# A change to a kernel

A Trainium2 kernel in raw Bass. Each change is traced through the code before it is run; then its result is given, and at the end why.

## The inputs

From the reference program:

~~~python
kernel_name = 'mk_gps_d2_gnn_r8_7fe35a'
~~~

The reference program's inputs, by name, type and shape:

~~~text
x: float32 [6250, 256]
src: int32 [100000]
dst: int32 [100000]
L0_gnn_w11: float32 [256, 256]
L0_gnn_b11: float32 [256]
L0_gnn_w12: float32 [256, 256]
L0_gnn_b12: float32 [256]
L0_gnn_w21: float32 [256, 256]
L0_gnn_b21: float32 [256]
L0_gnn_w22: float32 [256, 256]
L0_gnn_b22: float32 [256]
L0_mix_wq: float32 [256, 256]
L0_mix_wk: float32 [256, 256]
L0_mix_wv: float32 [256, 256]
L0_mix_wo: float32 [256, 256]
L0_mix_bo: float32 [256]
L0_mix_ln_k_g: float32 [64]
L0_mix_ln_k_b: float32 [64]
L0_mix_ln_v_g: float32 [64]
L0_mix_ln_v_b: float32 [64]
L0_ffn_weight: float32 [256, 256]
L0_ffn_bias: float32 [256]
L1_gnn_W: float32 [256, 64]
L1_gnn_Wl: float32 [4, 64]
L1_gnn_Wr: float32 [4, 64]
L1_gnn_b: float32 [64]
L1_mix_w_norm1: float32 [256]
L1_mix_w_qkv: float32 [256, 768]
L1_mix_w_out: float32 [256, 256]
L1_mix_b_out: float32 [256]
L1_mix_w_norm2: float32 [256]
L1_ffn_gamma: float32 [256]
L1_ffn_beta: float32 [256]
L1_ffn_Wr: float32 [256, 8]
L1_ffn_br: float32 [8]
L1_ffn_W1: float32 [8, 256, 512]
L1_ffn_b1: float32 [8, 512]
L1_ffn_W2: float32 [8, 512, 256]
L1_ffn_b2: float32 [8, 256]
~~~

## The kernel

This version passes the check below. Parts that the changes do not touch are left out, as marked.

~~~python
from contextlib import ExitStack
import concourse.bass as bass
from concourse import mybir
P = 128
# ... lines 5 to 10 stand in the diff
LANES = 125
COLS = E // LANES
CH = 10
CT = CH * TILES
BITS = 13
NOWHERE = (1 << BITS) - 1
SLOT_TILES = ((E + TILES * (P - 1)) // P + 7) // 8 * 8
SC = (SLOT_TILES + P - 1) // P
AW = 260
GW = 68
EXPERTS, HID = 8, 512
EX_TILES = ((2 * N + EXPERTS * (P - 1)) // P + 1) // 2 * 2
RING = 8
F32 = mybir.dt.float32
I32 = mybir.dt.int32
BF16 = mybir.dt.bfloat16
ALU = mybir.AluOpType
ACT = mybir.ActivationFunctionType
PE, DVE = mybir.EngineType.PE, mybir.EngineType.DVE
X_AXIS = mybir.AxisListType.X
class Stage:
    def __init__(self, nc, name):
        self.nc, self.name, self.ctx, self.taken = nc, name, ExitStack(), []
# ... lines 34 to 39 left out
    def sb(self, name, shape, dt=F32):
        return self.ctx.enter_context(self.nc.sbuf_tensor(f"{self.name}_{name}", shape, dt))
# ... lines 42 to 70 left out
def skewed(eng, behind, step):
    first = 2 + behind + behind % 2
    for i in range(-1, first):
        step(i, i % 2)
    with eng.Fori(first // 2, (TILES - 1) // 2) as q:
# ... lines 76 to 84 left out
    return i * 8 + (16 - 8 * s)
def dma_count_before(i, s):
    return i * 8 - 8 * s
def held(eng, turns):
    eng.sem_inc(turns, 1)
def cols(t, start, width):
    return t[:, bass.ds(start, width)]
def bins_of_round(nc, m, engine, r):
    return nc.values_load_multi_w_load_instructions(m.bin_row[0:1, bass.ds(r * RING, RING)], engines=(engine,),
                                                    min_val=0, max_val=TILES - 1,
                                                    skip_runtime_bounds_check_because="bins are clamped on the chip")[1]
def row_to_all(ap, parts=P):
    return ap.partition_broadcast(parts)
def stage_load(nc, m):
    with Stage(nc, "load") as st:
        nat = [st.sb(f"nat{k}", [P, 2, D]) for k in range(4)]
        gWs = st.sb("gWs", [P, 2, 64])
# ... lines 102 to 108 stand in the diff
        turned, copied = st.sem("turned"), st.sem("copied")
        pads, pads_out, next_set = st.sem("pads"), st.sem("pads_out"), st.sem("next_set")
        block = st.block()
        chunks = lambda w: w.rearrange("(c p) n -> p c n", p=P)
        count = [0]
        @block.sync
        def _(sp):
            def load(to, frm, **kw):
                sp.dma_start(to, frm, **kw).then_inc(loaded, 16)
                count[0] += 16
            load(src_i[:, :], m.src.rearrange("(p c) -> p c", p=LANES))
            load(dst_i[:, :], m.dst.rearrange("(p c) -> p c", p=LANES))
            sp.wait_ge(next_set, 1)
            load(m.next_i[0:LANES - 1, :], m.dst[COLS:E].rearrange("(p c) -> p c", c=COLS)[:, 0:1], allow_slow_non_contiguous=True)
            for k, w in enumerate((m.wk, m.wv, m.wo, m.fw)):
                load(nat[k][:, :, :], chunks(w))
            load(gWlr[0:4, :], m.gWr)
# ... lines 126 to 129 left out
            for to, frm in ((m.b11s, m.b11), (m.b21s, m.b21)):
                load(to[:, :], frm.rearrange("(c p) -> p c", p=P), allow_slow_non_contiguous=True)
            for to, frm in ((m.b12r, m.b12), (m.b22r, m.b22), (m.bor, m.bo), (m.fbr, m.fb), (m.gammar, m.gamma),
                            (m.betar, m.beta), (m.gbr, m.gb), (m.rbr, m.rb)):
                load(to[:, :], row_to_all(frm))
            for half in range(2):
                lo = 64 * half
                load(m.kgp[lo:lo + 64, :], m.kg.rearrange("(p a) -> p a", a=1))
                load(m.kbp[lo:lo + 64, :], m.kb.rearrange("(p a) -> p a", a=1))
                load(m.vgr[:, lo:lo + 64], row_to_all(m.vg))
                load(m.vbr[:, lo:lo + 64], row_to_all(m.vb))
            whole = (TILES - 1) * P
            for g in range(4):
                sp.dma_start(m.X[:, g * 12 * D:(g + 1) * 12 * D].rearrange("p (i d) -> p i d", d=D),
                             m.x[g * 12 * P:(g + 1) * 12 * P, :].rearrange("(i p) d -> p i d", p=P)).then_inc(x_in, 16)
            sp.wait_ge(x_clear, 1)
            sp.dma_start(m.X[0:TAIL, (TILES - 1) * D:TILES * D], m.x[whole:N, :]).then_inc(x_in, 16)
# ... lines 147 to 153 stand in the diff
        def _(pool):
            nc.gpsimd.memset(m.next_i[:, :], NOWHERE).then_inc(next_set, 1)
            nc.gpsimd.memset(m.X[:, (TILES - 1) * D:TILES * D], 0.0).then_inc(x_clear, 1)
            for t, v in ((m.ident, 0.0), (m.tri, 1.0), (m.ones, 1.0), (m.zeros, 0.0), (m.mask64, 1.0), (m.mask32, 1.0)):
# ... lines 158 to 163 stand in the diff
            nc.gpsimd.affine_select(out=m.tri[:, :], in_=m.tri[:, :], compare_op=ALU.is_ge, fill=0.0, base=-1,
                                    pattern=[[1, P]], channel_multiplier=-1)
            for t, w in ((m.mask64, 64), (m.mask32, 32)):
                v = t[:, :].rearrange("p (g j) -> p g j", j=w)
                nc.gpsimd.affine_select(out=v, in_=v, compare_op=ALU.is_ge, fill=0.0, base=0,
                                        pattern=[[-w, P // w], [0, w]], channel_multiplier=1)
                pool.drain()
                nc.gpsimd.affine_select(out=v, in_=v, compare_op=ALU.is_ge, fill=0.0, base=w - 1,
                                        pattern=[[w, P // w], [0, w]], channel_multiplier=-1)
            nc.gpsimd.iota(m.iota_row[:, :], [[1, P]], base=0, channel_multiplier=0, allow_small_or_imprecise_dtypes=True)
            nc.gpsimd.iota(m.slot_no[:, :], [[P, SC]], base=0, channel_multiplier=1, allow_small_or_imprecise_dtypes=True)
            pool.drain().then_inc(consts, 1)
        @block.tensor
        def _(pe):
            pe.wait_ge(consts, 1)
            pe.wait_ge(loaded, count[0])
            for k in range(4):
# ... lines 181 to 185 left out
            pe.wait_ge(copied, 1)
# ... lines 187 to 190 left out
            pe.wait_ge(copied, 2)
# ... lines 192 to 195 left out
        def _(act):
            act.wait_ge(consts, 1)
            nc.scalar.copy(m.tri_bf[:, :], m.tri[:, :])
            nc.scalar.copy(m.ident_bf[:, :], m.ident[:, :])
            nc.scalar.copy(m.ones_bf[:, :], m.ones[:, :])
            nc.scalar.copy(m.zeros_bf[:, :], m.zeros[:, 0:512])
            nc.scalar.activation(m.rest_bf[:, :], m.tri[:, :], ACT.Copy, bias=1.0, scale=-1.0)
            act.wait_ge(turned, 1)
            for k, (t, at) in enumerate(((m.wkvT, 0), (m.wkvT, D), (m.woT, 0), (m.fT, 0))):
                nc.scalar.copy(t[:, :, at:at + D], ps[k][:, :].rearrange("p (c n) -> p c n", c=2))
            act.drain().then_inc(copied, 1)
            act.wait_ge(turned, 2)
            nc.scalar.copy(gWT[:, :], ps[0][0:64, 0:D])
            nc.scalar.copy(gWlrT[:, :], ps[1][0:64, 0:8])
            nc.scalar.copy(m.gcat[:, :, 0:64], gWs[:, :, :])
            act.drain().then_inc(copied, 1)
            act.wait_ge(turned, 3)
            nc.scalar.copy(m.gcat[:, :, 64:72], ps[2][:, 0:16].rearrange("p (c n) -> p c n", c=2))
# ... lines 214 to 222 stand in the diff
        a, b = st.sb("a", [P, TILES]), st.sb("b", [P, TILES])
        var_done, root_done = st.sem("var_done"), st.sem("root_done")
        sent = st.sems("sent")
        block = st.block()
        if columns:
            @block.gpsimd
            def _(pool):
                send_columns(nc, m, pool, sent, *columns)
        @block.vector
        def _(v):
            flat = parts[:, :, :].rearrange("p i s -> p (i s)")
            with v.Fori(0, TILES // 7) as q:
                for k in range(7):
                    nc.vector.bn_stats(flat[:, bass.ds(q * 42 + k * 6, 6)], cols(m.X, q * (7 * D) + k * D, D))
            v.drain()
            f = lambda k: parts[:, :, k]
            nc.vector.tensor_tensor(a[:, :], f(1), f(4), ALU.add)
# ... lines 240 to 416 left out
def bin_tables(nc, m, st, v, t, hist, base, off_i, bin_f, bin_i, bin_out):
# ... lines 418 to 427 left out
    nc.vector.tensor_copy(base[:, :, :].rearrange("p c b -> p (c b)"), hist[:, 0:CT])
    v.drain()
    nc.vector.tensor_reduce(tot[:, :], base[:, :, :].rearrange("p c b -> p b c"), X_AXIS, ALU.add)
# ... lines 431 to 438 left out
    for j in range(CH):
        nc.vector.tensor_copy(spare[:, :], base[:, j, :])
        v.drain()
        nc.vector.tensor_copy(base[:, j, :], below[:, :])
# ... lines 443 to 449 left out
    nc.vector.tensor_scalar(ti[:, :], ti[:, :], 7, None, ALU.logical_shift_right)
# ... lines 451 to 459 left out
    over = lambda t: t.unsqueeze(1).broadcast_to([P, SC, TILES])
# ... lines 461 to 475 left out
    nc.vector.tensor_scalar(off[:, :], off[:, :], float(E), None, ALU.min)
# ... lines 477 to 479 left out
def one_hot_of_chunk(nc, m, to, c, key):
    bins = m.iota_row[0:LANES, 0:TILES].unsqueeze(1).broadcast_to([LANES, CH, TILES])
    k = cols(key, c * CH, CH).unsqueeze(2).broadcast_to([LANES, CH, TILES])
    return nc.vector.tensor_tensor(to[:, :, :], k, bins, ALU.is_equal)
class Ranking:
    def __init__(self, nc, m, st, key, base, run):
        self.nc, self.m, self.key, self.base, self.run = nc, m, key, base, run
        self.oh = [st.sb(f"rank_oh{s}", [LANES, CH, TILES], BF16) for s in range(2)]
        self.at = st.sb("at", [LANES, CH, TILES])
        self.oh_made, self.before, self.counted, self.after = (
            st.sem(s) for s in ("oh_made", "before", "counted", "after"))
    def flat(self, t):
        return t[:, :, :].rearrange("p c b -> p (c b)")
    def pe_sum(self, weights, rhs, start=False, stop=False):
        return self.nc.tensor.matmul(self.run[:, 0:CT], weights[0:LANES, :], rhs, start=start, stop=stop, skip_group_check=True)
    def pe_begin(self, pe, turns):
        self.pe_sum(self.m.ones_bf, self.m.zeros_bf[0:LANES, 0:CT], start=True)
# ... lines 497 to 505 left out
    def pe_end(self):
        self.pe_sum(self.m.ones_bf, self.m.zeros_bf[0:LANES, 0:CT], stop=True)
    def dve_one_hot(self, v, turns, c, s):
# ... lines 509 to 511 left out
        one_hot_of_chunk(self.nc, self.m, self.oh[s], c, self.key).then_inc(self.oh_made, 1)
    def dve_read(self, v, turns, c):
        v.wait_ge(self.before, c + 1)
        held(v, turns)
        self.nc.vector.tensor_tensor(self.flat(self.at), self.run[0:LANES, 0:CT], self.flat(self.base)[0:LANES, :],
                                     ALU.add).then_inc(self.counted, 1)
    def dve_rank(self, v, c, s):
        v.drain()
        self.nc.vector.tensor_tensor(self.flat(self.at), self.flat(self.at), self.flat(self.oh[s]), ALU.mult)
        v.drain()
        self.nc.vector.tensor_reduce(cols(self.key, c * CH, CH), self.at[:, :, :], X_AXIS, ALU.add)
        v.drain()
class Scatter:
    def __init__(self, nc, m, st, which):
        self.nc, self.m, self.which = nc, m, which
        self.idx, self.pay = st.sb("lanes_idx", [LANES, 2, 8], I32), st.sb("lanes_pay", [LANES, 2, 8], I32)
        self.copied, self.sent, self.turns = st.sem("copied"), st.sems("sent"), st.sem("turns_sc")
    def columns(self, pool, first, count):
        def batch(c, s):
# ... lines 531 to 538 stand in the diff
                pool.indirect_dma_start(self.m.edges[self.which].rearrange("(e a) -> e a", a=1),
                                        bass.IndirectOffsetOnAxis(ap=self.idx[:, s, k:k + 1], axis=0),
                                        self.pay[:, s, k:k + 1], None).then_inc(self.sent[s], 16)
        in_twos(pool, count // 8, batch)
        for s in range(2):
            pool.wait_ge(self.sent[s], count * 8)
def send_columns(nc, m, pool, sent, first, count):
    edges = m.edges[1].rearrange("(e a) -> e a", a=1)
    for g in range(count // 8):
        if g >= 2:
            pool.wait_ge(sent[g % 2], g // 2 * 128)
        for j in range(first + g * 8, first + g * 8 + 8):
            pool.indirect_dma_start(edges, bass.IndirectOffsetOnAxis(ap=m.rank_i[:, j:j + 1], axis=0),
                                    m.packed[:, j:j + 1], None).then_inc(sent[g % 2], 16)
    for g in range(max(count // 8 - 2, 0), count // 8):
        pool.wait_ge(sent[g % 2], (g // 2 + 1) * 128)
def stage_begin(nc, m):
    with Stage(nc, "begin") as st:
        CHUNKS, DVE_RING, POOL_RING, KEEP = COLS // CH, 3, 3, 4
        key = st.sb("key", [LANES, COLS])
        base = st.sb("base", [P, CH, TILES])
        off_i, bin_f = st.sb("off_i", [P, SC], I32), st.sb("bin_f", [P, SC])
        bin_i = [st.sb(f"bin_i{k}", [P, SC], I32) for k in range(2)]
        oh = [[st.sb(f"oh{w}{k}", [LANES, CH, TILES], BF16) for k in range(n)] for w, n in ((0, DVE_RING), (1, POOL_RING))]
        tables = (*(st.sb(n, [P, TILES]) for n in ("tot", "a", "b", "start", "below")), st.sb("ti", [P, TILES], I32),
                  st.sb("off", [P, SC]), st.sb("cmp", [P, SC, TILES]))
        raw, part = (st.sb(n, [P, SC, P], I32) for n in ("raw", "part"))
        loc, nbr = (st.sb(n, [P, SC, P]) for n in ("loc", "nbr"))
        key_i = part[:, :, :].rearrange("p c n -> p (c n)")[0:LANES, 0:COLS]
        down = nbr[:, :, :].rearrange("p c n -> p (c n)")[0:LANES, 0:COLS - 1]
        wrong, bin_f2 = st.sb("wrong", [LANES, 4]), st.sb("bin_f2", [P, SC])
        parts = st.sb("parts", [P, TILES, 6])
        va, vb = st.sb("va", [P, TILES]), st.sb("vb", [P, TILES])
        xn, rx, xt = (st.sb(n, [P, w, D]) for n, w in (("xn", KEEP), ("rx", 2), ("xt", 2)))
        hist, tr = [st.ps(f"hist{k}") for k in range(2)], [st.ps(f"tr{k}") for k in range(4)]
        pt = [st.ps(f"pt{k}") for k in range(2)]
        ranking, scatter = Ranking(nc, m, st, key, base, tr[0]), Scatter(nc, m, st, 0)
        (src_keys, apart, oh0_made, oh0_used, oh1_made, oh1_used, hist0_done, hist1_done, wrong_made, wrong_sum, known, ranked, off_made,
         slots_ready, slots_turned, var_done, root_done, xn_made, xn_turned, rx_made, xt_made) = (st.sem(n) for n in (
             "src_keys", "apart", "oh0_made", "oh0_used", "oh1_made", "oh1_used", "hist0_done", "hist1_done", "wrong_made", "wrong_sum",
             "known", "ranked", "off_made", "slots_ready", "slots_turned", "var_done", "root_done", "xn_made", "xn_turned",
             "rx_made", "xt_made"))
        as_is, bin_out, bin_stored, bin_in, sorted_in = (st.sem(n) for n in ("as_is", "bin_out", "bin_stored", "bin_in", "sorted_in"))
        out_rx, out_xt = st.sems("out_rx"), st.sems("out_xt")
        t_v, t_t = st.sem("turns_v"), st.sem("turns_t")
        block = st.block()
        flat = lambda t: t[:, :, :].rearrange("p c b -> p (c b)")
# ... lines 586 to 596 stand in the diff
            for c in range(CHUNKS):
                if c >= DVE_RING:
                    v.wait_ge(oh0_used, c - DVE_RING + 1)
                one_hot_of_chunk(nc, m, oh[0][c % DVE_RING], c, key).then_inc(oh0_made, 1)
            nc.vector.tensor_scalar(m.next_i[:, :], m.next_i[:, :], 7, None, ALU.logical_shift_right)
            nc.vector.tensor_tensor(down, key[:, 0:COLS - 1], key[:, 1:COLS], ALU.is_gt)
            v.drain()
            nc.vector.tensor_copy(wrong[:, 0:1], m.next_i[:, :])
            nc.vector.tensor_reduce(wrong[:, 1:2], down, X_AXIS, ALU.add)
            v.drain()
            nc.vector.tensor_tensor(wrong[:, 2:3], key[:, COLS - 1:COLS], wrong[:, 0:1], ALU.is_gt)
            v.drain()
            nc.vector.tensor_tensor(wrong[:, 3:4], wrong[:, 1:2], wrong[:, 2:3], ALU.add).then_inc(wrong_made, 1)
            v.wait_ge(hist0_done, 1)
            v.wait_ge(wrong_sum, 1)
            bin_tables(nc, m, st, v, tables, hist[0], base, off_i, bin_f, bin_i[0], bin_out)
            nc.vector.tensor_scalar(va[0:1, 0:1], hist[0][0:1, CT:CT + 1], 1.0, None, ALU.min)
            v.drain()
            nc.vector.tensor_copy(m.unsorted[:, :], va[0:1, 0:1])
            v.drain().then_inc(known, 1)
            v.wait_ge(known, 1)
            with v.If(v.value_load(m.unsorted[0:1, 0:1], min_val=0, max_val=1) != 0):
                ranking.dve_one_hot(v, t_v, 0, 0)
                def chunk(c, s):
                    ranking.dve_read(v, t_v, c)
                    ranking.dve_rank(v, c, s)
                    if not (isinstance(c, int) and c == CHUNKS - 1):
                        ranking.dve_one_hot(v, t_v, c + 1, 1 - s)
                chunk(0, 0)
                chunk(1, 1)
                with v.Fori(1, CHUNKS // 2 - 1) as q:
                    chunk(q * 2, 0)
# ... lines 629 to 635 stand in the diff
                nc.vector.bn_stats(parts[:, i, :], m.X[:, i * D:(i + 1) * D])
            v.drain()
            f = lambda k: parts[:, :, k]
            nc.vector.tensor_tensor(va[:, :], f(1), f(4), ALU.add)
            nc.vector.tensor_tensor(vb[:, :], f(1), f(4), ALU.subtract)
            nc.vector.tensor_tensor(m.rms_out[:, :], f(2), f(5), ALU.add)
            v.drain()
            nc.vector.tensor_scalar(m.mean[:, :], va[:, :], 0.5, None, ALU.mult)
            nc.vector.scalar_tensor_tensor(out=vb[:, :], in0=vb[:, :], scalar=0.25, in1=vb[:, :], op0=ALU.mult, op1=ALU.mult)
            v.drain()
            nc.vector.scalar_tensor_tensor(out=vb[:, :], in0=m.rms_out[:, :], scalar=1.0 / D, in1=vb[:, :], op0=ALU.mult, op1=ALU.add)
            v.drain()
            nc.vector.tensor_scalar(va[:, :], vb[:, :], 1e-5, None, ALU.add)
            v.drain().then_inc(var_done, 1)
            v.wait_ge(sorted_in, 16 * SC)
            nc.vector.tensor_scalar(part[:, :, :], raw[:, :, :], NOWHERE, None, ALU.bitwise_and)
            v.drain()
            nc.vector.tensor_copy(loc[:, :, :], part[:, :, :])
            v.drain()
            nc.vector.tensor_scalar(part[:, :, :], raw[:, :, :], BITS, None, ALU.logical_shift_right)
# ... lines 656 to 677 left out
            bin_tables(nc, m, st, v, tables, hist[1], m.base, m.off_i, m.bin_f, bin_i[1], bin_out)
        @block.gpsimd
        def _(pool):
            pool.wait_ge(src_keys, 1)
            bins = m.iota_row[0:LANES, 0:TILES].unsqueeze(1).broadcast_to([LANES, CH, TILES])
            for c in range(CHUNKS):
                if c == IF_AT:
                    pool.wait_ge(as_is, 16)
                    pool.wait_ge(known, 1)
                    with pool.If(pool.value_load(m.unsorted[0:1, 0:1], min_val=0, max_val=1) != 0):
                        pool.wait_ge(ranked, 1)
                        scatter.columns(pool, 0, COLS)
                    pool.wait_ge(off_made, 1)
                    for k in range(SC):
                        pool.indirect_dma_start(raw[:, k, :], None, m.edges[0].rearrange("(r c) -> r c", c=P),
# ... lines 693 to 695 left out
                keys = m.key[:, c * CH:(c + 1) * CH].unsqueeze(2).broadcast_to([LANES, CH, TILES])
                nc.gpsimd.tensor_tensor(oh[1][c % POOL_RING][:, :, :], keys, bins, ALU.subtract).then_inc(apart, 1)
        @block.tensor
        def _(pe):
            def open_sum(which):
                nc.tensor.matmul(hist[which][:, 0:CT], m.ones_bf[0:LANES, :], m.zeros_bf[0:LANES, 0:CT], start=True, stop=False,
                                 skip_group_check=True)
            def close_sum(which):
                return nc.tensor.matmul(hist[which][:, 0:CT], m.ones_bf[0:LANES, :], m.zeros_bf[0:LANES, 0:CT], start=False,
                                        stop=True, skip_group_check=True)
            def add_dst(c):
                pe.wait_ge(oh0_made, c + 1)
                nc.tensor.matmul(hist[0][:, 0:CT], m.ones_bf[0:LANES, :], flat(oh[0][c % DVE_RING]), start=False, stop=False,
                                 skip_group_check=True).then_inc(oh0_used, 1)
            def add_src(c):
                pe.wait_ge(oh1_made, c + 1)
                nc.tensor.matmul(hist[1][:, 0:CT], m.ones_bf[0:LANES, :], flat(oh[1][c % POOL_RING]), start=False, stop=False,
# ... lines 713 to 721 left out
            nc.tensor.matmul(hist[0][:, CT:CT + 1], m.ones[0:LANES, :], wrong[:, 3:4], start=True, stop=True).then_inc(wrong_sum, 1)
# ... lines 723 to 757 left out
        def _(act):
            def one_hot(c):
# ... lines 760 to 763 left out
                nc.scalar.activation(d, d, ACT.Relu, bias=m.ones[0:LANES, 0:1], scale=-1.0).then_inc(oh1_made, 1)
            for c in range(IF_AT + 6):
                one_hot(c)
            act.wait_ge(var_done, 1)
            nc.scalar.activation(m.rms_out[:, :], va[:, :], ACT.Sqrt).then_inc(root_done, 1)
            for i in range(TILES):
                act.wait_ge(xn_made, i + 1)
                if i >= 2:
                    act.wait_ge(out_rx[i % 2], i // 2 * 16)
                nc.scalar.activation(rx[:, i % 2, :], xn[:, i % KEEP, :], ACT.Relu).then_inc(rx_made, 1)
                act.wait_ge(xn_turned, i + 1)
                if i >= 2:
                    act.wait_ge(out_xt[i % 2], i // 2 * 16)
                nc.scalar.copy(xt[:, i % 2, :], pt[i % 2][:, 0:D]).then_inc(xt_made, 1)
                if i % 2 == 1 and IF_AT + 6 + i // 2 < CHUNKS:
                    one_hot(IF_AT + 6 + i // 2)
        @block.sync
        def _(sp):
            def bins_out(which):
                sp.wait_ge(bin_out, which + 1)
# ... lines 784 to 790 stand in the diff
            for i in range(TILES):
                sp.wait_ge(rx_made, i + 1)
                sp.dma_start(m.relu_xn_table[i * P:(i + 1) * P, :], rx[:, i % 2, :]).then_inc(out_rx[i % 2], 16)
                sp.wait_ge(xt_made, i + 1)
                sp.dma_start(m.xnT[i * P:(i + 1) * P, :], xt[:, i % 2, :]).then_inc(out_xt[i % 2], 16)
            for k in range(2):
                sp.wait_ge(out_rx[k], 16 * ((TILES + 1 - k) // 2))
                sp.wait_ge(out_xt[k], 16 * ((TILES + 1 - k) // 2))
            sp.wait_ge(bin_in, 16)
            bins_out(1)
def stage_slots(nc, m, which):
    with Stage(nc, f"slots{which}") as st:
        raw = st.sb("raw", [P, SC, P], I32)
        part = st.sb("part", [P, SC, P], I32)
        loc, nbr = st.sb("loc", [P, SC, P]), st.sb("nbr", [P, SC, P])
        bin_f2 = st.sb("bin_f2", [P, SC])
        pt = [st.ps(f"pt{k}") for k in range(4)]
        sorted_in, slots_ready, turned, bin_in = (st.sem(s) for s in ("sorted_in", "slots_ready", "turned", "bin_in"))
        block = st.block()
        @block.gpsimd
        def _(pool):
            for c in range(SC):
                pool.indirect_dma_start(raw[:, c, :], None, m.edges[which].rearrange("(r c) -> r c", c=P),
# ... lines 814 to 820 left out
        def _(v):
            nc.vector.tensor_scalar(bin_f2[:, :], m.bin_f[:, :], -float(P), None, ALU.mult)
            v.wait_ge(sorted_in, 16 * SC)
            shift, keep = (ALU.logical_shift_right, BITS), (ALU.bitwise_and, NOWHERE)
# ... lines 825 to 846 left out
def stage_conv(nc, m, name, table, rank_sources, sum_keys):
    with Stage(nc, name) as st:
        NB, DEEP = 4, 4
        msg = st.sb("msg", [P, DEEP * RING, D])
        S = st.sb("S", [P, 2, RING, P])
        ps = [st.ps(f"ps{k}") for k in range(NB)]
        ranking = Ranking(nc, m, st, m.key, m.base, st.ps("run")) if rank_sources else None
# ... lines 854 to 859 left out
        ROUNDS, CHUNKS = SLOT_TILES // RING, COLS // CH
        def in_rounds(eng, body):
            def four(q, ranked=True, keyed=4):
                for h in range(DEEP):
                    r = q * DEEP + h
                    body(r, h, r if rank_sources and ranked else None,
# ... lines 866 to 897 left out
        def _(act):
# ... lines 899 to 905 left out
            def one_hots(r, h):
# ... lines 907 to 909 left out
                for k in range(RING):
                    nc.scalar.activation(S[:, h, k, :], m.iota_row[:, :], ACT.Square, bias=cols(m.LOC, r * RING + k, 1), scale=-1.0)
# ... lines 912 to 923 left out
        def _(v):
            def tile(r, h, chunk, keys):
# ... lines 926 to 930 left out
                    kv.dve_norm(v, tv, keys - 1)
                starts = [v.snap(b * AW) for b in bins_of_round(nc, m, DVE, r)]
                for k in range(RING):
                    v.drain()
                    v.wait_ge(summed, r * RING + k + 1)
                    acc = cols(m.ACC, starts[k], D)
                    nc.vector.tensor_tensor(acc, acc, ps[k % NB][:, 0:D], ALU.add).then_inc(added, 1)
                if keys is not None and h % 2 == 1:
                    kv.dve_center(v, tv, keys)
                if chunk is not None:
                    ranking.dve_rank(v, r, h % 2)
            if sum_keys:
                nc.vector.memset(kv.vn[:, :, :], 1.0)
            if rank_sources:
                ranking.dve_one_hot(v, tv, 0, 0)
            in_rounds(v, tile)
            if sum_keys:
# ... lines 948 to 954 stand in the diff
                pe.wait_ge(got[h], landed(r, h))
                pe.wait_ge(got_last[h], last_landed(r, h))
                pe.wait_ge(s_made, r + 1)
                held(pe, tt)
                for k in range(RING):
                    if k % 2 == 0 and (k >= NB or not (isinstance(r, int) and r == 0)):
                        pe.wait_ge(added, r * RING + k - 2)
                        held(pe, tt)
                    nc.tensor.matmul(ps[k % NB][:, 0:D], S[:, h % 2, k, :], msg[:, h * RING + k, :], start=True,
                                     stop=True).then_inc(summed, 1)
                if keys is not None and h % 2 == 0:
                    if not (isinstance(keys, int) and keys == 0):
                        kv.pe_sums(pe, tt, keys - 1)
                    kv.pe_project(pe, tt, keys)
                if chunk is not None:
                    ranking.pe_rest(pe, tt, r, h % 2)
                if chunk is not None and not last_chunk(r):
# ... lines 972 to 982 left out
def stage_mlp(nc, m, name, w1, b1, w2, b2, last, columns):
    with Stage(nc, name) as st:
# ... lines 985 to 996 left out
        def _(act):
            def first(i, s):
# ... lines 999 to 1001 left out
                nc.scalar.copy(hs[s][:, :], cols(m.ACC, i * AW, D)).then_inc(taken, 1)
            def tile(i, s, rows):
                if isinstance(i, int) and i == 0:
                    first(0, 0)
                if not (isinstance(i, int) and i == TILES - 1):
                    first(i + 1, 1 - s)
# ... lines 1008 to 1063 left out
        def _(v):
            def tile(i, s, rows):
# ... lines 1066 to 1070 left out
                if not last:
                    v.drain()
                    nc.vector.tensor_scalar(a[s][:, :], b[s][:, :], 0.0, None, ALU.max).then_inc(out_made, 1)
                    nc.vector.tensor_scalar(cols(m.ACC, i * AW, D), b[s][:, :], 0.0, None, ALU.max)
# ... lines 1075 to 1077 left out
                x = cols(m.X, i * D, D)
# ... lines 1079 to 1114 left out
def stage_ffn(nc, m, columns):
    with Stage(nc, "ffn") as st:
# ... lines 1117 to 1127 left out
        def _(v):
            def norm(i, s):
# ... lines 1130 to 1132 left out
                nc.vector.tensor_scalar(xn[s][:, :], cols(m.X, i * D, D), cols(m.mean, i, 1), cols(m.rstd, i, 1),
                                        ALU.subtract, ALU.mult).then_inc(xn_made, 1)
            def added(i, s):
# ... lines 1136 to 1139 left out
                x = cols(m.X, i * D, D)
# ... lines 1141 to 1179 left out
def stage_attn_kv(nc, m, columns):
    W2 = P + 1
    with Stage(nc, "akv") as st:
# ... lines 1183 to 1196 left out
        def _(v):
# ... lines 1198 to 1200 left out
            def norm(i, s):
# ... lines 1202 to 1204 left out
                nc.vector.tensor_scalar(xr[s][:, :], cols(m.X, i * D, D), cols(m.mean, i, 1), cols(m.rms_in, i, 1),
# ... lines 1206 to 1232 left out
        def _(act):
# ... lines 1234 to 1241 left out
            def tile(i, s, rows):
# ... lines 1243 to 1251 left out
                nc.scalar.activation(g[s][:, :], pg[s][:, 0:72], ACT.Copy, scale=cols(m.rms_out, i, 1)).then_inc(g_made, 1)
                nc.scalar.activation(cols(m.EL, i * 4, 4), pg[s][:, 68:72], ACT.Copy, scale=cols(m.rms_out, i, 1))
# ... lines 1254 to 1319 left out
def stage_attn_q(nc, m, columns):
    with Stage(nc, "aq") as st:
# ... lines 1322 to 1412 left out
        def _(v):
# ... lines 1414 to 1419 left out
            def queries(i, s):
# ... lines 1421 to 1426 left out
                nc.vector.tensor_scalar(cols(m.ACC, i * AW, D), cols(m.X, i * D, D), cols(m.mean, i, 1), cols(m.rstd, i, 1),
                                        ALU.subtract, ALU.mult)
            def divided(i, s):
# ... lines 1430 to 1437 left out
                acc = cols(m.ACC, i * AW, D)
# ... lines 1439 to 1445 left out
            def out_added(i, s):
                v.wait_ge(out_ps, i + 1)
                held(v, tv)
                acc = cols(m.ACC, i * AW, D)
# ... lines 1450 to 1460 left out
def stage_attn_add(nc, m, columns):
    with Stage(nc, "aadd") as st:
# ... lines 1463 to 1472 left out
        def _(v):
            with v.Fori(0, TILES // 7) as q:
                for k in range(7):
                    nc.vector.bn_stats(parts[:, bass.ds(q * 42 + k * 6, 6)], cols(m.ACC, q * (7 * AW) + k * AW, D))
# ... lines 1477 to 1490 left out
            def tile(i, s, rows):
                h, x = cols(m.ACC, i * AW, D), cols(m.X, i * D, D)
                nc.vector.tensor_tensor(t[s][:, :], h, m.mw2r[:, :], ALU.mult)
                v.drain()
                nc.vector.scalar_tensor_tensor(out=t[s][:, :], in0=t[s][:, :], scalar=cols(r, i, 1), in1=h, op0=ALU.mult, op1=ALU.add)
# ... lines 1496 to 1502 left out
def stage_gat(nc, m):
    with Stage(nc, "gat") as st:
# ... lines 1505 to 1507 left out
        S = st.sb("S", [P, 2, RING, P])
# ... lines 1509 to 1551 left out
        def _(act):
            def one_hots(r, h):
# ... lines 1554 to 1556 left out
                for k in range(RING):
                    nc.scalar.activation(SB[:, h, k, :], m.iota_row[:, :], ACT.Square, bias=cols(m.LOC, r * RING + k, 1), scale=-1.0)
# ... lines 1559 to 1585 left out
        def _(pe):
# ... lines 1587 to 1596 left out
            def step(r, h):
# ... lines 1598 to 1610 left out
                if there(r + 3):
# ... lines 1612 to 1615 left out
                    for j in range(RING):
                        mm = nc.tensor.matmul(pel[half][:, j * 12:j * 12 + 12], ST[:, half, j, :],
                                              cols(el3[:, :, :, :].rearrange("p i c q -> p (i c q)"), starts[j], 12),
# ... lines 1619 to 1625 left out
        def _(v):
# ... lines 1627 to 1638 left out
            def add(r, h, k, start):
# ... lines 1640 to 1642 left out
                acc = cols(m.ACC, start, AW)
# ... lines 1644 to 1837 left out
def stage_route(nc, m):
    with Stage(nc, "route") as st:
# ... lines 1840 to 1845 left out
        ni = st.sb("ni", [P, EXPERTS], I32)
# ... lines 1847 to 1849 left out
        diff, powed, oh_made, counted = (st.sem(n) for n in ("diff", "powed", "oh_made", "counted"))
        block = st.block()
        f = lambda t: t[:, :, :].rearrange("p i e -> p (i e)")
        over = lambda t: t.unsqueeze(2).broadcast_to(T8)
        exps = m.iota_row[:, 0:EXPERTS].unsqueeze(1).broadcast_to(T8)
        @block.vector
        def _(v):
# ... lines 1857 to 1903 left out
            nc.vector.tensor_scalar(ni[:, :], ni[:, :], 7, None, ALU.logical_shift_right)
# ... lines 1905 to 1942 left out
def stage_dispatch(nc, m):
    with Stage(nc, "dispatch") as st:
        xm = [st.sb(f"xm{s}", [P, D]) for s in range(4)]
        at = [st.sb(f"at{s}", [P, 2], I32) for s in range(4)]
# ... lines 1947 to 1968 left out
        def _(act):
            def tile(i, s, rows):
# ... lines 1971 to 1973 left out
                nc.scalar.copy(at[s][:, 0:1], cols(m.pos_i[:, 0, :], i, 1))
                nc.scalar.copy(at[s][:, 1:2], cols(m.pos_i[:, 1, :], i, 1))
# ... lines 1976 to 1989 left out
def stage_experts(nc, m):
    with Stage(nc, "experts") as st:
# ... lines 1992 to 1999 left out
        first = lambda t: isinstance(t, int) and t == 0
        def experts_of(engine, t):
            lo, n = (t, 1) if first(t) else (t - 1, 2)
# ... lines 2003 to 2025 left out
        def _(pe):
# ... lines 2027 to 2034 left out
            def third(t, s, e):
# ... lines 2036 to 2039 left out
                for c in range(4):
                    mm = nc.tensor.matmul(po[s][:, 0:D], ht[s][:, c * P:c * P + P], cols(m.W2E, e * (4 * D) + c * D, D),
                                          start=(c == 0), stop=(c == 3))
                mm.then_inc(y_ps, 1)
            def tile(t, s):
# ... lines 2045 to 2052 left out
                if not first(t):
# ... lines 2054 to 2058 left out
                for c in range(2):
                    mm = nc.tensor.matmul(ph[s][:, :], xt[s][:, c * P:c * P + P], cols(m.W1E, e * (2 * HID) + c * HID, HID),
                                          start=(c == 0), stop=(c == 1))
                mm.then_inc(h_ps, 1)
                if not first(t):
# ... lines 2064 to 2068 left out
        def _(act):
# ... lines 2070 to 2075 left out
            def tile(t, s):
# ... lines 2077 to 2081 left out
                if not first(t):
# ... lines 2083 to 2091 left out
        def _(v):
            def out(t, s, e):
# ... lines 2094 to 2097 left out
                nc.vector.tensor_tensor(y[s][:, :], po[s][:, 0:D], cols(m.B2E, e * D, D), ALU.add).then_inc(y_made, 1)
            def tile(t, s):
# ... lines 2100 to 2104 left out
                nc.vector.tensor_tensor(hb[s][:, :], ph[s][:, :], cols(m.B1E, e * HID, HID), ALU.add).then_inc(hb_made, 1)
                if not first(t):
# ... lines 2107 to 2109 left out
def stage_combine(nc, m):
    with Stage(nc, "combine") as st:
        y1, y2, o = ([st.sb(f"{n}{s}", [P, D]) for s in range(4)] for n in ("y1", "y2", "o"))
        at = [st.sb(f"at{s}", [P, 2], I32) for s in range(4)]
# ... lines 2114 to 2117 left out
        def _(act):
            def tile(i, s, rows):
# ... lines 2120 to 2122 left out
                nc.scalar.copy(at[s][:, 0:1], cols(m.pos_i[:, 0, :], i, 1))
                nc.scalar.copy(at[s][:, 1:2], cols(m.pos_i[:, 1, :], i, 1))
# ... lines 2125 to 2148 left out
                nc.vector.scalar_tensor_tensor(out=o[s][0:rows, :], in0=y2[s][0:rows, :], scalar=m.gate[0:rows, 1, bass.ds(i, 1)],
                                               in1=y1[s][0:rows, :], op0=ALU.mult, op1=ALU.add).then_inc(out_made, 1)
            over_tiles_by_four(v, tile)
        @block.sync
        def _(sp):
            def tile(i, s, rows):
                sp.wait_ge(out_made, i + 1)
                held(sp, ts)
                sp.dma_start(m.out[bass.ds(i * P, rows), :], o[s][0:rows, :]).then_inc(stored[s], 16)
            over_tiles_by_four(sp, tile)
            for s in range(4):
                sp.wait_ge(stored[s], 16 * ((TILES + 3 - s) // 4))
class Memory:
    pass
def stages_before_attention(nc, m, dense):
    def sb(name, shape, dt=F32):
        return dense.enter_context(nc.sbuf_tensor(name, shape, dt))
# ... lines 2166 to 2172 stand in the diff
    m.wqs, m.woT, m.fT, m.w11s, m.w12s, m.w21s, m.w22s, m.mixM = (
        sb(n, [P, 2, D]) for n in ("wqs", "woT", "fT", "w11s", "w12s", "w21s", "w22s", "mixM"))
    m.wkvT = sb("wkvT", [P, 2, 2 * D])
    m.kv_sum, m.v_sum = sb("kv_sum", [P, 2 * (P + 1)]), sb("v_sum", [P, 2 * (P + 1)])
    m.gcat = sb("gcat", [P, 2, 72])
    m.b11s, m.b21s = (sb(n, [P, 2]) for n in ("b11s", "b21s"))
    m.b12r, m.b22r, m.bor, m.fbr = (sb(n, [P, D]) for n in ("b12r", "b22r", "bor", "fbr"))
    m.kgp, m.kbp = sb("kgp", [P, 1]), sb("kbp", [P, 1])
    m.vgr, m.vbr = sb("vgr", [P, P]), sb("vbr", [P, P])
    stage_load(nc, m)
    stage_begin(nc, m)
    stage_conv(nc, m, "conv1", m.relu_xn_table, True, False)
    stage_mlp(nc, m, "mlp1", m.w11s, m.b11s, m.w12s, m.b12r, False, (0, 136))
    stage_conv(nc, m, "conv2", m.conv1_table, False, True)
    m.wqkvs = sb("wqkvs", [P, 2, 3 * D])
    m.wouts = sb("wouts", [P, 2, D])
    m.boutr, m.mw2r = (sb(n, [P, D]) for n in ("boutr", "mw2r"))
    stage_mix(nc, m, (136, 8))
    stage_mlp(nc, m, "mlp2", m.w21s, m.b21s, m.w22s, m.b22r, True, (144, 144))
    stage_stats(nc, m, "stats1", 1e-5, columns=(288, 16))
    stage_ffn(nc, m, (304, 80))
    stage_stats(nc, m, "stats2", 1e-5, with_rms=True, columns=(384, 16))
    stage_attn_kv(nc, m, (400, 152))
    stage_attn_q(nc, m, (552, 160))
    stage_attn_add(nc, m, (712, 88))
    stage_slots(nc, m, 1)
def stages(nc, m):
# ... lines 2200 to 2206 stand in the diff
        m.ACC = sb("ACC", [P, TILES * AW])
        m.EL = sb("EL", [P, TILES * 4])
        m.gbr = sb("gbr", [P, 64])
        with ExitStack() as dense:
            stages_before_attention(nc, m, dense)
        stage_gat(nc, m)
        stage_heads_to_router(nc, m)
    with ExitStack() as experts:
        def sb(name, shape, dt=F32):
            return experts.enter_context(nc.sbuf_tensor(name, shape, dt))
        m.pos_i = sb("pos_i", [P, 2, TILES], I32)
        m.gate = sb("gate", [P, 2, TILES])
        m.exp_row = sb("exp_row", [1, P], I32)
        m.W1E = sb("W1E", [P, EXPERTS * 2 * HID])
        m.W2E = sb("W2E", [P, EXPERTS * 4 * D])
        m.B1E = sb("B1E", [P, EXPERTS * HID])
        m.B2E = sb("B2E", [P, EXPERTS * D])
        stage_route(nc, m)
        stage_dispatch(nc, m)
        stage_experts(nc, m)
        stage_combine(nc, m)
def gps_program(nc, args, out):
    with ExitStack() as ctx:
        m = Memory()
        (m.x, m.src, m.dst, m.w11, m.b11, m.w12, m.b12, m.w21, m.b21, m.w22, m.b22, m.wq, m.wk, m.wv, m.wo, m.bo,
         m.kg, m.kb, m.vg, m.vb, m.fw, m.fb, m.gW, m.gWl, m.gWr, m.gb, m.mw1, m.wqkv, m.wout, m.bout, m.mw2, m.gamma,
         m.beta, m.rW, m.rb, m.eW1, m.eb1, m.eW2, m.eb2, m.out) = (*args, out)
        def sb(name, shape, dt=F32):
            return ctx.enter_context(nc.sbuf_tensor(name, shape, dt))
        def dram(name, shape, dt=F32):
            return nc.dram_tensor(name, shape, dt).ap()
        m.relu_xn_table = dram("relu_xn_table", [NPAD, D])
        m.conv1_table = dram("conv1_table", [NPAD, D])
        m.attn_table = dram("attn_table", [NPAD, GW])
        m.xnT = dram("xnT", [NPAD, D])
        m.xrT = dram("xrT", [NPAD, D])
# ... lines 2243 to 2249 stand in the diff
        m.iota_row = sb("iota_row", [P, P])
        m.slot_no = sb("slot_no", [P, SC])
        m.tri = sb("tri", [P, P])
        m.ones = sb("ones", [P, P])
        m.zeros = sb("zeros", [P, 2 * AW])
        m.L = m.zeros[:, 0:TILES * EXPERTS]
        m.mask64 = sb("mask64", [P, P])
        m.mask32 = sb("mask32", [P, P])
        m.tri_bf, m.rest_bf, m.ones_bf = (
            sb(n, [P, P], BF16) for n in ("tri_bf", "rest_bf", "ones_bf"))
        m.ident_bf = sb("ident_bf", [P, P], BF16)
        m.zeros_bf = sb("zeros_bf", [P, 512], BF16)
        m.gammar, m.betar = (
            sb(n, [P, D]) for n in ("gammar", "betar"))
        m.rbr = sb("rbr", [P, EXPERTS])
        m.rWs = sb("rWs", [P, 2, EXPERTS])
        m.mean, m.rstd, m.rms_in, m.rms_out = (
            sb(n, [P, TILES]) for n in ("mean", "rstd", "rms_in", "rms_out"))
        stages(nc, m)
_INS = ['x', 'src', 'dst', 'L0_gnn_w11', 'L0_gnn_b11', 'L0_gnn_w12', 'L0_gnn_b12', 'L0_gnn_w21', 'L0_gnn_b21',
# ... lines 2270 to 2273 left out
def kernel(**inputs):
# ... lines 2275 to 2280 left out
    for name in _INS:
        a = _np.ascontiguousarray(inputs[name])
        arrays[f"in_{name}_dram"] = a
        args.append(nc.dram_tensor(f"in_{name}_dram", a.shape, _mybir.dt.from_np(a.dtype), kind="ExternalInput").ap())
    out = nc.dram_tensor("out_0_dram", (N, D), F32, kind="ExternalOutput").ap()
# ... lines 2286 to 2288 left out
~~~

## The check

Each version is built for the chip and then run in the instruction-level simulator with its race detector on. The run must end, and the outputs must be finite and agree with the reference within bounds. A version can fail by a data race, a semaphore race, a deadlock, NaN or inf, wrong values, a read of memory that it has not written, or a refusal by the build. The simulator fills memory that was never written with NaN and refuses most reads of bytes that still belong to an earlier tile.

## Change 1, to the kernel above

~~~diff
--- before.py
+++ after.py
@@ -5,6 +5,7 @@
 N, D = 6250, 256
 E = 100000
 EDGE_ROOM = (E + 2 * P - 1) // P * P
+SIDE = EDGE_ROOM
 TILES = (N + P - 1) // P
 TAIL = N - (TILES - 1) * P
 NPAD = TILES * P
@@ -102,7 +103,7 @@
         gWlr = st.sb("gWlr", [8, 64])
         gWT = st.sb("gWT", [64, D])
         gWlrT = st.sb("gWlrT", [64, 8])
-        pad_dst, pad_src = (st.sb(n, [1, EDGE_ROOM - E], I32) for n in ("pad_dst", "pad_src"))
+        pad_dst, pad_src = st.sb("pad_dst", [1, EDGE_ROOM - E], I32), st.sb("pad_src", [1, SIDE + P - E], I32)
         src_i, dst_i = (st.sb(n, [LANES, COLS], I32) for n in ("src_i", "dst_i"))
         ps = [st.ps(f"ps{k}") for k in range(4)]
         loaded, x_in, x_clear, consts, steps = (st.sem(s) for s in ("loaded", "x_in", "x_clear", "consts", "steps"))
@@ -147,7 +148,7 @@
             sp.wait_ge(x_in, 80)
             sp.wait_ge(pads, 1)
             sp.dma_start(m.edges[0][E:EDGE_ROOM].rearrange("(a b) -> a b", a=1), pad_dst[:, :]).then_inc(pads_out, 16)
-            sp.dma_start(m.edges[1][E:EDGE_ROOM].rearrange("(a b) -> a b", a=1), pad_src[:, :]).then_inc(pads_out, 16)
+            sp.dma_start(m.edges[1][E:SIDE + P].rearrange("(a b) -> a b", a=1), pad_src[:, :]).then_inc(pads_out, 16)
             sp.wait_ge(pads_out, 32)
             sp.wait_ge(loaded, count[0])
         @block.gpsimd
@@ -158,6 +159,8 @@
                 nc.gpsimd.memset(t[:, :], v)
             nc.gpsimd.memset(pad_dst[:, :], NOWHERE)
             nc.gpsimd.memset(pad_src[:, :], NOWHERE << BITS)
+            nc.gpsimd.memset(m.packed[:, :], 0)
+            nc.gpsimd.iota(m.rank_i[:, :], [[0, COLS]], base=SIDE - LANES, channel_multiplier=1)
             pool.drain().then_inc(pads, 1)
             nc.gpsimd.affine_select(out=m.ident[:, :], in_=m.ident[:, :], compare_op=ALU.not_equal, fill=1.0, base=0,
                                     pattern=[[-1, P]], channel_multiplier=1)
@@ -214,9 +217,10 @@
         @block.vector
         def _(v):
             v.wait_ge(loaded, count[0])
-            nc.vector.tensor_scalar(m.packed[:, :], src_i[:, :], BITS, None, ALU.logical_shift_left)
-            v.drain()
-            nc.vector.tensor_tensor(m.packed[:, :], m.packed[:, :], dst_i[:, :], ALU.bitwise_or)
+            v.wait_ge(pads, 1)
+            nc.vector.tensor_scalar(m.packed[0:LANES, :], src_i[:, :], BITS, None, ALU.logical_shift_left)
+            v.drain()
+            nc.vector.tensor_tensor(m.packed[0:LANES, :], m.packed[0:LANES, :], dst_i[:, :], ALU.bitwise_or)
 def stage_stats(nc, m, name, eps, with_rms=False, columns=None):
     with Stage(nc, name) as st:
         parts = st.sb("parts", [P, TILES, 6])
@@ -531,8 +535,8 @@
             if reused(c):
                 pool.wait_ge(self.sent[s], (c - s) * 64)
                 held(pool, self.turns)
-            self.nc.gpsimd.tensor_copy(self.idx[:, s, :], cols(self.m.rank_i, c * 8 + first, 8)).then_inc(self.copied, 1)
-            self.nc.gpsimd.tensor_copy(self.pay[:, s, :], cols(self.m.packed, c * 8 + first, 8)).then_inc(self.copied, 1)
+            self.nc.gpsimd.tensor_copy(self.idx[:, s, :], cols(self.m.rank_i[0:LANES, :], c * 8 + first, 8)).then_inc(self.copied, 1)
+            self.nc.gpsimd.tensor_copy(self.pay[:, s, :], cols(self.m.packed[0:LANES, :], c * 8 + first, 8)).then_inc(self.copied, 1)
             pool.wait_ge(self.copied, c * 2 + 2)
             held(pool, self.turns)
             for k in range(8):
@@ -586,11 +590,11 @@
         IF_AT = 60
         @block.vector
         def _(v):
-            nc.vector.tensor_scalar(key_i, m.packed[:, :], BITS + 7, None, ALU.logical_shift_right)
+            nc.vector.tensor_scalar(key_i, m.packed[0:LANES, :], BITS + 7, None, ALU.logical_shift_right)
             v.drain()
             nc.vector.tensor_copy(m.key[:, :], key_i).then_inc(src_keys, 1)
             v.drain()
-            nc.vector.tensor_scalar(key_i, m.packed[:, :], NOWHERE, 7, ALU.bitwise_and, ALU.logical_shift_right)
+            nc.vector.tensor_scalar(key_i, m.packed[0:LANES, :], NOWHERE, 7, ALU.bitwise_and, ALU.logical_shift_right)
             v.drain()
             nc.vector.tensor_copy(key[:, :], key_i)
             v.drain()
@@ -629,7 +633,7 @@
                     chunk(q * 2 + 1, 1)
                 chunk(CHUNKS - 2, 0)
                 chunk(CHUNKS - 1, 1)
-                nc.vector.tensor_copy(m.rank_i[:, :], key[:, :]).then_inc(ranked, 1)
+                nc.vector.tensor_copy(m.rank_i[0:LANES, :], key[:, :]).then_inc(ranked, 1)
             nc.vector.tensor_scalar(bin_f2[:, :], bin_f[:, :], -float(P), None, ALU.mult)
             v.drain().then_inc(off_made, 1)
             for i in range(TILES):
@@ -784,7 +788,7 @@
                 sp.dma_start(m.bin_dram[which].rearrange("(c p) -> p c", p=P), bin_i[which][:, :],
                              allow_slow_non_contiguous=True).then_inc(bin_stored, 16)
                 sp.wait_ge(bin_stored, 16 * (which + 1))
-            sp.dma_start(m.edges[0][0:E].rearrange("(p c) -> p c", p=LANES), m.packed[:, :]).then_inc(as_is, 16)
+            sp.dma_start(m.edges[0][0:E].rearrange("(p c) -> p c", p=LANES), m.packed[0:LANES, :]).then_inc(as_is, 16)
             sp.wait_ge(as_is, 16)
             bins_out(0)
             sp.dma_start(m.bin_row[:, :], m.bin_dram[0].rearrange("(a c) -> a c", a=1)).then_inc(bin_in, 16)
@@ -948,7 +952,7 @@
                 kv.dve_norm(v, tv, TILES - 1)
                 kv.dve_end(v)
             if rank_sources:
-                nc.vector.tensor_copy(m.rank_i[:, :], m.key[:, :])
+                nc.vector.tensor_copy(m.rank_i[0:LANES, :], m.key[:, :])
         @block.tensor
         def _(pe):
             def sums(r, h, chunk, keys):
@@ -2166,7 +2170,7 @@
     m.next_i = sb("next_i", [LANES, 1], I32)
     m.unsorted = sb("unsorted", [1, 1], I32)
     m.key = sb("key", [LANES, COLS])
-    m.rank_i = sb("rank_i", [LANES, COLS], I32)
+    m.rank_i = sb("rank_i", [P, COLS], I32)
     m.base = sb("base", [P, CH, TILES])
     m.off_i, m.bin_f = sb("off_i", [P, SC], I32), sb("bin_f", [P, SC])
     m.kvbd = sb("kvbd", [P, 2, P + 4])
@@ -2200,7 +2204,7 @@
     with ExitStack() as graph:
         def sb(name, shape, dt=F32):
             return graph.enter_context(nc.sbuf_tensor(name, shape, dt))
-        m.packed = sb("packed", [LANES, COLS], I32)
+        m.packed = sb("packed", [P, COLS], I32)
         m.GI = sb("GI", [P, SC * P], I32)
         m.LOC = sb("LOC", [P, SC * P])
         m.bin_row = sb("bin_row", [1, SC * P], I32)
@@ -2243,7 +2247,7 @@
         m.xm = dram("xm", [NPAD, D])
         m.expert_in = dram("expert_in", [EX_TILES * P, D])
         m.expert_out = dram("expert_out", [EX_TILES * P, D])
-        m.edges = [nc.dram_tensor(f"edges_by_{e}", [EDGE_ROOM], I32).ap() for e in ("dst", "src")]
+        m.edges = [nc.dram_tensor(f"edges_by_{e}", [n], I32).ap() for e, n in (("dst", EDGE_ROOM), ("src", SIDE + P))]
         m.bin_dram = [nc.dram_tensor(f"bins_by_{e}", [SC * P], I32).ap() for e in ("dst", "src")]
         m.X = sb("X", [P, TILES * D])
         m.ident = sb("ident", [P, P])
~~~

### Trace

1. Hunks in order.
- `SIDE = EDGE_ROOM` is a new constant.
- `pad_src` grows to `[1, SIDE + P - E]`, and its DMA now covers `m.edges[1][E:SIDE + P]` on `pads_out`.
- GpSimd gains `memset(m.packed[:, :], 0)` and `iota(m.rank_i[:, :], ...)` ahead of `pool.drain().then_inc(pads, 1)`.
- VectorE in `stage_load` gains `v.wait_ge(pads, 1)` and writes `m.packed[0:LANES, :]`.
- The `Scatter.batch` copies, both `key_i` reads, both `m.rank_i` writes and the `as_is` DMA are sliced to `0:LANES`.
- `m.rank_i` and `m.packed` become `[P, COLS]`.
- `m.edges[1]` becomes `SIDE + P` long.
- `send_columns` is not edited, but its operands `m.rank_i[:, j:j + 1]` and `m.packed[:, j:j + 1]` go from 125 to 128 partitions.

2. Numbers. EDGE_ROOM = (100000 + 255) // 128 * 128. 128 × 783 = 100224 ≤ 100255 < 100352, so SIDE = 100224. `edges[1]` holds 100352 = 784 × 128 elements, so the `"(r c) -> r c", c=P` view in `stage_slots` still divides. `pad_src` has 100352 − 100000 = 352 columns, equal to the DMA range. It is still one DMA, so `wait_ge(pads_out, 32)` is met by two increments of 16.

3. Space. `packed` and `rank_i` keep 800 × 4 = 3200 bytes per partition; an allocation takes the same byte range on all 128 partitions whatever its height. `pad_src` grows by 512 bytes within the load stage only.

4. The iota. With `[[0, COLS]]`, `base=SIDE - LANES` = 100099 and `channel_multiplier=1`, partition p gets 100099 + p in every column. Partitions 125, 126, 127 hold 100224, 100225, 100226, all below 100352. The dtype is I32, so no imprecise-dtype flag is called for. A free step of 0 also appears in the `affine_select` patterns; whether `iota` takes it the Trainium skill does not say. The output is SBUF from partition 0, which GpSimd may write.

5. Do the new GpSimd instructions collide with neighbours? The memsets before them write `pad_dst` and `pad_src`; the new two write `m.packed` and `m.rank_i`, distinct tensors, and read nothing. The drain follows and carries `pads`. VectorE's first write of `m.packed[0:LANES, :]` stands behind `v.wait_ge(pads, 1)`, which closes the write-after-write against the memset. `pads` has one increment, so both waiters, SP and VectorE, are met by the same event. GpSimd waits on nothing before that increment, so no cycle forms.

6. Written before read. Rows 125..127 of `m.packed` are zero from the memset; those of `m.rank_i` come from the iota. Both tensors are allocated before `stage_load` runs, `packed` in `stages` and `rank_i` in `stages_before_attention`, and stay alive through `stage_attn_add`. Rows 0..124 of `rank_i` are overwritten in `conv1` by `tensor_copy(m.rank_i[0:LANES, :], m.key[:, :])`, stages after the iota. All sliced operands are 125 × 800 against `key_i`, `key`, `src_i`, and start at partition 0. `cols(m.rank_i[0:LANES, :], ...)` slices an access pattern again, the form of `cols(m.pos_i[:, 0, :], i, 1)`; the result is `[125, 8]`, matching `self.idx[:, s, :]`. The `edges[0]` scatter therefore never sees the side indices, which would lie outside its 100224 elements.

7. `send_columns`, within one DMA. Column j scatters 128 values. Rows 0..124 go to ranks, which the sort places within 0..E−1 (the padding begins at E). Rows 125..127 go to 100224..100226. The 128 indices are distinct, meeting the rule of the Trainium skill, "DMA: Bandwidth & Descriptors", that indices be unique inside one scatter.

8. `send_columns`, across DMAs. Does anything order two DMAs that write the same element? First call, `mlp1`, columns (0, 136), 17 groups.
- g = 0: `if g >= 2` is false, no wait. j = 0..7 are issued back to back, each with `.then_inc(sent[0], 16)`.
- g = 1: no wait; j = 8..15 on `sent[1]`.
- g = 2: `wait_ge(sent[0], 128)` orders group 2 after group 0 only; group 1 may be in flight.
- g = 8: waits `sent[0]` ≥ 512, then eight more unordered DMAs.
- g = 16: waits 1024; the tail waits `sent[1]` ≥ 1024 and `sent[0]` ≥ 1152.
The counts are unchanged, since the same page states that an SWDGE DMA posts all 16 increments whatever its shape. Before the change each column wrote ranks no other column wrote. Now j = 0 and j = 1 both write `edges[1][100224]`, `[100225]` and `[100226]`, with no wait between them. That page also states that sharing a queue does not order two DMAs: a later descriptor may finish its write first. This is an unordered write-after-write on DRAM, up to sixteen DMAs deep.

9. How much does that overlap weigh? Every such write carries 0, from the memset rows of `m.packed`, so the final bytes do not depend on the order and no value can change through it. The other side: the destination operand `edges` is the whole tensor in every one of these DMAs, before and after. The passing version already issues eight of them with no wait. A detector that compared declared destination patterns would have refused that version, so either it compares the elements actually addressed, and then reports j = 0 against j = 1, or it does not track scatter destinations. The Trainium skill does not say which. By the definition of the check, two writes of the same memory that nothing orders are a race, equal values or not.

10. Do the zeros reach a result? `stage_slots(nc, m, 1)` gathers rows of 128 through offsets derived from `off`, clamped by `tensor_scalar(off, off, float(E), None, ALU.min)`. The lines turning `off` into `off_i` are left out. As an element offset, 100000 + 127 = 100127 < 100224; as a row, 100000 // 128 = 781, and even row 782 ends at 100223. The side row 783 lay outside the old tensor, so the unchanged gather cannot address it. The pad DMA writes 100224..100351 in `stage_load` and is awaited there by `sp.wait_ge(pads_out, 32)`, long before `mlp1`; the whole tensor is defined.

11. Weighing. Shapes, space, semaphore counts and initialisation close (steps 2 to 6); values are untouched (step 10). One fault remains, structural on every schedule and independent of the input: the scatters of `send_columns` all write elements 100224..100226 of `edges[1]` with no wait inside a group, first at j = 0 and j = 1 in `mlp1`. A build refusal of the iota would come earlier but has no printed support. The version passes only if the detector ignores scatter destinations. The forecast is a data race on `edges_by_src`.

Verdict before the run: it fails with a data race (chance of passing: 42 in 100).

### Result

The version failed with a data race.

~~~text
RaceCondition: Single-core race (core 0)
WRITE(edges_by_src) without proper synchronization with prior op WRITE(edges_by_src) that updates mlp1_sent0 to 16, but this WRITE only waited on mlp1_sent0 >= 0 since its last clear or decrement (160 increments before that are not counted). Both are SDMA packets (numbered per (queue, engine) ring, over the whole run, in the order their producers registered them): prior is packet #839 on SWDGE queue 0 (qPoolDynamic) engine 15; current is packet #840 on SWDGE queue 0 (qPoolDynamic) engine 15: same ring (engine 15), but no packet from #839 up to (not including) #840 carries DMB or WB, and a bit  [cut]
Prior Instruction I-9248 :  PL DMACopy out=[dt.int32@edges_by_src_set:[[1, 100352], [1, 1]]] in=[dt.int32@packed_set:[[800, 128], [1, 1]], dt.int32@rank_i_set:[[800, 128], [1, 1]], R[Pool_last_index_9246]] queue=qPoolDynamic mode=Copy oob_is_err=True cce_op=AluOpType.bypass single_packet=False ant_dge_precooked=False  update:S[mlp1_sent0]+=16
Current Instruction I-9251 :  PL DMACopy out=[dt.int32@edges_by_src_set:[[1, 100352], [1, 1]]] in=[dt.int32@packed_set+1:[[800, 128], [1, 1]], dt.int32@rank_i_set+1:[[800, 128], [1, 1]], R[Pool_last_index_9249]] queue=qPoolDynamic mode=Copy oob_is_err=True cce_op=AluOpType.bypass single_packet=False ant_dge_precooked=False  update:S[mlp1_sent0]+=16
~~~

## Trying a fix

Step 8 found this fault. The message, cut after "and a bit", names its pair: prior I-9248 reads `rank_i_set` column 0, current I-9251 column 1, packets #839 and #840 of engine 15. Both reach 100224..100226 unordered; columns in flight together need distinct side elements.

~~~diff
--- before.py
+++ after.py
@@ -161,5 +161,6 @@
             nc.gpsimd.memset(pad_src[:, :], NOWHERE << BITS)
             nc.gpsimd.memset(m.packed[:, :], 0)
-            nc.gpsimd.iota(m.rank_i[:, :], [[0, COLS]], base=SIDE - LANES, channel_multiplier=1)
+            nc.gpsimd.iota(m.rank_i[:, :].rearrange("p (g j) -> p g j", j=16), [[0, COLS // 16], [3, 16]], base=SIDE - LANES,
+                           channel_multiplier=1)
             pool.drain().then_inc(pads, 1)
             nc.gpsimd.affine_select(out=m.ident[:, :], in_=m.ident[:, :], compare_op=ALU.not_equal, fill=1.0, base=0,
~~~

Column j now uses side elements 100224 + 3·(j mod 16) to 100226 + 3·(j mod 16), at most 100271, below 100352. Two adjacent groups of eight never overlap; group g reuses only those of group g − 2, whose full count it awaits, and each stage's tail awaits its last two groups. Space and semaphore counts stay. The remaining risks are the two-dimensional `iota` form and a hidden fault in a later stage; both look small. Chance of passing: 87 in 100.

The patched version passed the check.

The pass confirms that separate side elements, reused only after a counted wait, satisfy the detector, and that the two-dimensional `iota` is accepted; the patched version was not run on a chip. The patch cures the overlap and gives up nothing of the change. The forecast's "each stage's tail awaits its last two groups" fails for `stage_mix(nc, m, (136, 8))`: it has one group, and awaits that.

## Why change 1 failed

The Trainium skill, "DMA: Bandwidth & Descriptors", gives the rule: a shared queue or engine does not order the writes of two DMAs, and the ordering a kernel author has is a wait on the completion semaphore. The original kernel had the same unwaited scatters, protected by ranks that differ for every lane and column.

By the code, every colliding write carries the 0 of `memset(m.packed[:, :], 0)`, so the final bytes do not depend on order and only the checker objects (not run on a chip).

The trace in hindsight. Step 8 decided it. The two runs together settle step 9's doubt: the detector follows the elements a scatter addresses, even when the values written are equal, since the patched version changes only the side indices and passes. They also settle step 4's doubt: `iota` with a step of 0 built and ran. Step 7's range 0..E−1 for the ranks and step 10's gather offsets rested on left-out lines; the failing run stopped in `mlp1`, before `stage_slots`, but the patched version ran through it, and its pass agrees with both.

To carry over. When the index and payload tensors of an indirect scatter gain filler partitions, list the destination of each filler lane across all DMAs in flight without a semaphore wait, not only within one DMA. A dump address repeated in columns with no such wait or explicit drain between them is an unordered write-after-write even when every payload is zero.
